# A change to a kernel

A Trainium2 kernel in raw Bass. Each change is traced through the code before it is run; then its result is given, and at the end why.

## The inputs

The reference program's inputs, by name, type and shape:

~~~text
L0_attn_x: float32 [4, 512, 128]
L0_attn_Wq: float32 [128, 128]
L0_attn_bq: float32 [128]
L0_attn_Wk: float32 [2, 128, 128]
L0_attn_bk: float32 [2, 128]
L0_attn_Wv: float32 [2, 128, 128]
L0_attn_bv: float32 [2, 128]
L0_attn_Wo: float32 [128, 128]
L0_attn_bo: float32 [128]
L0_attn_ln_g: float32 [128]
L0_attn_ln_b: float32 [128]
L0_ffn_gate_w: float32 [32, 128]
L0_ffn_gate_bias: float32 [32]
L0_ffn_expert_gate: float32 [32, 64, 128]
L0_ffn_expert_up: float32 [32, 64, 128]
L0_ffn_expert_down: float32 [32, 128, 64]
L0_ffn_shared_gate: float32 [128, 128]
L0_ffn_shared_up: float32 [128, 128]
L0_ffn_shared_down: float32 [128, 128]
L1_attn_W_up: float32 [128, 128]
L1_attn_W_v: float32 [128, 128]
L1_attn_W_proj: float32 [128, 128]
L1_attn_identity: float32 [128]
L1_attn_W_scan_raw: float32 [128, 128]
L1_ffn_gate_w: float32 [8, 128]
L1_ffn_gate_b: float32 [8]
L1_ffn_w1: float32 [8, 128, 512]
L1_ffn_b1: float32 [8, 512]
L1_ffn_w2: float32 [8, 512, 128]
L1_ffn_b2: float32 [8, 128]
~~~

## The kernel

This version passes the check below. Parts that the changes do not touch are left out, as marked.

~~~python
from contextlib import ExitStack
import numpy as np
import concourse.bass as bass
from concourse import mybir
F32 = mybir.dt.float32
BF16 = mybir.dt.bfloat16
F32R = mybir.dt.float32r
ALU = mybir.AluOpType
ACT = mybir.ActivationFunctionType
AX_X = mybir.AxisListType.X
P = 128
B, N = 4, 512
TB = N // P
NT = B * TB
E0, I0 = 32, 64
PAIRS = E0 * I0 // P
GROUPS, GE = 4, 8
TOP0 = 8
E1, H1 = 8, 512
HC = H1 // P
HEADS, HD = 16, 8
LANES, LD = 4, 32
LEVELS = 9
PAD = N // 2
LN_EPS = 1e-5
RMS_EPS = 1e-8
ROUTED = 2.5
FAR = -2.0 ** 127
EXP_LN = "natural_log_exp_and_others"
SHARED = 29 * 1024
CONSTS = 17
IDENT_READY = 3
POLAR = [(8.51425808, -25.281576, 18.7673094), (4.2570752, -3.16016629, 0.586476766),
# ... lines 34 to 38 left out
POLAR_PER_BATCH = len(POLAR) // B
UNITS = PAIRS + 1
HEAD = 6
def is_turn(i, peeled):
    return isinstance(i, int) and i == peeled
def turn_positions(i):
    return range(UNITS - HEAD if is_turn(i, -1) else 0, UNITS - HEAD if is_turn(i, B - 1) else UNITS)
def unit_at(i, p):
    u = (p + HEAD) % UNITS
    gated = i * PAIRS + (p + HEAD if p + HEAD < UNITS else p + HEAD - 1)
    return i * UNITS + (p + HEAD), u, gated
def pair_user(n, p):
    return n if p == 0 else n - 2 if p == 1 else n - 1
def ring_user(n, p):
    return n - 1 if p < 2 else n - 4 if p == 2 else n - 2
def after(engine, semaphore, value):
    if not isinstance(value, int) or value > 0:
        engine.wait_ge(semaphore, value)
def build(nc, x_d, cols_d, rows_d, gate0_bias_d, gate1_bias_d, attn_w_d, gate0_d, wg_d, wu_d, wd_d,
          scan_raw_d, l1_w_d, gate1_d, w1_d, b1_d, w2_d, b2_d, out_d):
    ctx = ExitStack()
    with ctx:
        def sb(name, shape, dt=F32):
            return ctx.enter_context(nc.sbuf_tensor(name, shape, dt))
        def sem(name):
            return ctx.enter_context(nc.semaphore(name))
        shared = sb("shared", [P, SHARED])
        used = {0: 0, 1: 0}
        def carve(layer, shape):
            size = int(np.prod(shape[1:]))
            v = shared[:, used[layer]:used[layer] + size]
            used[layer] += size
            assert used[layer] <= SHARED
            dims = "abcdef"[:len(shape) - 1]
            if len(dims) > 1:
                v = v.rearrange(f"p ({' '.join(dims)}) -> p {' '.join(dims)}", **dict(zip(dims, shape[1:])))
            return v
        bank = [ctx.enter_context(nc.psum_tensor(f"bank{k}", [P, 512], F32)) for k in range(8)]
# ... lines 77 to 86 left out
        l1_w = sb("l1_w", [P, 3, P])
        gate1_w = sb("gate1_w", [P, E1])
        w1 = sb("w1", [P, HC, P])
        b1 = sb("b1", [P, E1, HC])
        w2 = sb("w2", [P, HC, P])
        b2 = sb("b2", [E1, P])
# ... lines 93 to 102 left out
        xnT = sb("xnT", [P, B * N])
# ... lines 104 to 164 left out
        gate1 = sb("gate1", [P, NT, E1])
        xT = carve(1, [P, B, PAD + N])
        x_tok = carve(1, [P, B, TB, P])
        left_tok = carve(1, [P, B, TB, P])
        leftT = carve(1, [P, B, N])
        sumT = carve(1, [P, B, N])
        prod = carve(1, [P, 2, TB, LANES, LANES, LD])
        score = carve(1, [P, 2, TB, LANES, LANES])
        v_tok = carve(1, [P, 2, TB, P])
        smax = sb("smax", [P, 2, TB, LANES])
        ssub = carve(1, [P, 2, TB, LANES, LANES])
        sexp = carve(1, [P, 2, TB, LANES, LANES])
        ssum = sb("ssum", [P, 2, TB, LANES])
        mark = used[1]
        used[1] += 2048
# ... lines 180 to 183 left out
        emask = carve(1, [P, NT, E1])
        probs1 = carve(1, [P, NT, E1])
        used[1] = mark
        mix = carve(1, [P, 2, TB, LANES, LANES, LD])
        mix2 = carve(1, [P, 2, TB, LANES, 2, LD])
        z = carve(1, [P, 2, TB, P])
        z_sq = carve(1, [P, 2, TB, P])
        z_ss = sb("z_ss", [P, 2, TB, LANES])
        eps_ss = sb("eps_ss", [P, 2, TB, LANES])
        z_ms = sb("z_ms", [P, 2, TB, LANES])
        z_ln = sb("z_ln", [P, 2, TB, LANES])
        z_rs = sb("z_rs", [P, 2, TB, LANES])
        z_r = sb("z_r", [P, 2, TB, LANES])
        zn = carve(1, [P, TB, P])
        mark = used[1]
        gate1T = carve(1, [P, B * N])[0:E1]
        used[1] = mark
        hT = carve(1, [P, HC, N])
        b1_now = sb("b1_now", [P, HC])
        gate1_now = sb("gate1_now", [P, NT])
        acc = carve(1, [P, NT, P])
        qvT = leftT
        S = {}
        def s(name):
            if name not in S:
                S[name] = sem(name)
            return S[name]
        for name in (
            "ld_x0 ld_x1 ld_x2 ld_x3 ld_w1_0 ld_w1_1 ld_w1_2 ld_w1_3 ld_scan ld_small ld_l1 st_out const "
            "polar_const polar_sq_done polar_sum_mm polar_sum_cp polar_r_done polar_x0 ln_stat ln_var_done "
            "ln_pow ln_norm xnT_mm xnT_cp wfold wog_done borow_mm borow_cp gram_mm gram_cp m1_mm m1_cp st_mm "
            "st0_cp st_cp mq_mm mq_cp at_mm at_stat at_var at_pow at_norm atT_mm atT_cp so_mm so_cp logit_mm "
            "sig_done parts_done g0T_mm g0T_cp g_mm u_mm gb_mm silu_done gu_done h0_done dn_mm y0_silu y0T_mm "
            "sg_done x1_done polar_ai_done polar_a_mm polar_gx_cp polar_ab_done polar_a2_mm polar_b_done "
            "polar_x_mm polar_x_cp l1_stat l1_var l1_pow l1_norm x1T_mm x1T_cp log1_mm log1_cp lsub_done "
            "lexp_done gate1_done g1T_mm g1T_cp acc_mm uptok_mm pad_done state_mm xT_cp leftT_cp left_mm "
            "left_tok_cp sum_done prod_done last_prod score_done smax_done ssub_done sexp_done ssum_done v_mm "
            "v_cp mix_done last_mix mix2_done z_done zsq_done zss_done epsss_done zms_done zln_done zrs_done "
            "zr_done zn_done xtok_done ffn_up ffn_relu ffn_down ffn_acc qT_mm b1_now_done gate_now_done v1_mm "
            "v1_cp qv_done yp_mm gl1_done o_mul o_done route0_step route1_step ld_wd ld_wg ld_wu "
            "w_hi_done w_lo_done xnT_lo_done ld_w2 acc_done acc_zero ecmp_zero xnT_hi_cp "
        ).split():
            s(name)
        block = ctx.enter_context(nc.Block())
        @block.sync
        def _(sp):
# ... lines 230 to 240 left out
            sp.dma_start(wd[:], wd_d).then_inc(s("ld_wd"), 16)
            sp.dma_start(l1_w[:], l1_w_d).then_inc(s("ld_l1"), 16)
            sp.dma_start(gate1_w[:], gate1_d).then_inc(s("ld_l1"), 16)
            sp.dma_start(gate1_bias[:], gate1_bias_d.partition_broadcast(P)).then_inc(s("ld_l1"), 16)
            sp.dma_start(b1[:], b1_d).then_inc(s("ld_l1"), 16)
            sp.dma_start(b2[:], b2_d).then_inc(s("ld_l1"), 16)
            for c in range(HC):
                sp.dma_start(w1[:, c], w1_d[0, :, c]).then_inc(s(f"ld_w1_{c}"), 16)
# ... lines 249 to 262 left out
        def _(pool):
# ... lines 264 to 315 left out
            for b in range(B):
                g.tensor_scalar(xT[:, b, 0:PAD], ones[:, 0:1].broadcast_to([P, PAD]), cols[:, 3:4], 1.0,
                                ALU.mult, ALU.mult).then_inc(s("pad_done"), 1)
            g.memset(ecmp[:], 0.0).then_inc(s("ecmp_zero"), 1)
            g.memset(acc[:], 0.0).then_inc(s("acc_zero"), 1)
            def sum_inputs(k, b):
                pool.wait_ge(s("leftT_cp"), k + 1)
                g.tensor_tensor(sumT[:, b], leftT[:, b], xT[:, b, PAD:PAD + N],
                                ALU.add).then_inc(s("sum_done"), 1)
            def last_product(k, b):
                pool.wait_ge(s("left_tok_cp"), k + 1)
                pool.wait_ge(s("xtok_done"), k + 1)
                g.tensor_tensor(prod[:, b % 2, :, :, LANES - 1],
                                left_tok[:, b].rearrange("p j (l d) -> p j l d", l=LANES),
                                x_tok[:, b, :, (LANES - 1) * LD:].unsqueeze(2).broadcast_to([P, TB, LANES, LD]),
                                ALU.mult).then_inc(s("last_prod"), 1)
            def last_mix(k, b):
                pool.wait_ge(s("sexp_done"), k + 1)
                pool.wait_ge(s("v_cp"), k + 1)
                g.tensor_tensor(mix[:, b % 2, :, :, LANES - 1],
                                sexp[:, b % 2, :, :, LANES - 1].unsqueeze(3).broadcast_to([P, TB, LANES, LD]),
                                v_tok[:, b % 2, :, (LANES - 1) * LD:].unsqueeze(2).broadcast_to([P, TB, LANES, LD]),
                                ALU.mult).then_inc(s("last_mix"), 1)
            def halve_mix(k, b):
                pool.wait_ge(s("mix_done"), k + 1)
                pool.wait_ge(s("last_mix"), k + 1)
                g.tensor_tensor(mix2[:, b % 2].rearrange("p j l m d -> p (j l) (m d)"),
                                mix[:, b % 2, :, :, 0:2].rearrange("p j l m d -> p (j l) (m d)"),
                                mix[:, b % 2, :, :, 2:4].rearrange("p j l m d -> p (j l) (m d)"),
                                ALU.add).then_inc(s("mix2_done"), 1)
            def rms_factor(k, b):
                pool.wait_ge(s("zrs_done"), k + 1)
                g.tensor_tensor(z_r[:, b % 2], z_rs[:, b % 2], inv_lane[:], ALU.mult).then_inc(s("zr_done"), 1)
            def scale_z(k, b):
                pool.wait_ge(s("zr_done"), k + 1)
                g.tensor_tensor(zn[:].rearrange("p j (l d) -> p j l d", l=LANES),
                                z[:, b % 2].rearrange("p j (l d) -> p j l d", l=LANES),
                                z_r[:, b % 2].unsqueeze(3).broadcast_to([P, TB, LANES, LD]), ALU.mult).then_inc(s("zn_done"), 1)
            def new_state(k, b):
                pool.wait_ge(s("zn_done"), k + 1)
                g.tensor_tensor(x_tok[:, b], zn[:], left_tok[:, b], ALU.add).then_inc(s("xtok_done"), 1)
            def slot(k, b, this=True, before=True, before2=True, ahead=True):
                if before:
                    halve_mix(k - 1, (b - 1) % B)
                if before2:
                    rms_factor(k - 2, (b - 2) % B)
                    scale_z(k - 2, (b - 2) % B)
                    new_state(k - 2, (b - 2) % B)
                if ahead:
                    sum_inputs(k + 1, (b + 1) % B)
                    last_product(k + 1, (b + 1) % B)
                if this:
                    last_mix(k, b)
            def level(lev, first=False):
                for j in range(B):
                    slot(lev * B + (j + 1), (j + 1) % B, before2=not (first and j == 0))
# ... lines 372 to 385 left out
        def _(pe):
            def mm(out, lhsT, rhs, start=True, stop=True):
                return nc.tensor.matmul(out, lhsT, rhs, start=start, stop=stop)
            def tr(out, in_, idm=None):
                return nc.tensor.transpose(out, in_, ident[:] if idm is None else idm)
# ... lines 391 to 393 left out
            def tokens_to_channels0(b):
                pe.wait_ge(s("ln_norm"), b + 1)
                if b == 3:
                    pe.wait_ge(s("polar_sum_cp"), 1)
                for j in range(TB):
                    last = tr(bank[4 + b][:, j * P:(j + 1) * P], xn[:, b * TB + j, 0:P])
                last.then_inc(s("xnT_mm"), 1)
            def router_logits0(b):
                pe.wait_ge(s("xnT_cp"), b + 1)
                for t in range(b * TB, (b + 1) * TB):
                    last = mm(bank[3][:, t * E0:(t + 1) * E0], xnT[:, t * P:(t + 1) * P], gate0_w[:])
                last.then_inc(s("logit_mm"), 1)
# ... lines 406 to 458 left out
            def attention_to_channels(b):
                pe.wait_ge(s("at_norm"), b + 1)
                pe.wait_ge(s("g0T_cp"), b + 1)
                for j in range(TB):
                    last = tr(bank[4 + b][:, j * P:(j + 1) * P], attn_n[:, b * TB + j])
                last.then_inc(s("atT_mm"), 1)
            def attention_output(b):
                pe.wait_ge(s("atT_cp"), b + 1)
                for j in range(TB):
                    t = b * TB + j
                    mm(bank[b][:, j * P:(j + 1) * P], attn_nT[:, t * P:(t + 1) * P], wo_g[:], True, False)
                    last = mm(bank[b][:, j * P:(j + 1) * P], ones[0:1, :], borow[:], False, True)
                last.then_inc(s("so_mm"), 1)
# ... lines 472 to 482 left out
            def split_product(out, m, u, cols_):
                mm(out, wgu_hi[:, m, u], xnT_lo[:, cols_], True, False)
                mm(out, wgu_hi[:, m, u], xnT_hi[:, cols_], False, False)
                return mm(out, wgu_lo[:, m, u], xnT_hi[:, cols_], False, True)
            def down(n, u, third, batch):
                pe.wait_ge(s("h0_done"), n + 1)
                if u == 0:
                    after(pe, s("y0_silu"), batch)
                mm(bank[6][:], wd[:, u], h0[:, third], u == 0, u == UNITS - 1).then_inc(s("dn_mm"), 1)
# ... lines 492 to 507 left out
            def silu_y_tokens(i):
                pe.wait_ge(s("y0_silu"), i + 1)
                pe.wait_ge(s("polar_x_cp"), (i + 1) * POLAR_PER_BATCH)
                for j in range(TB):
                    last = tr(bank[7][:, j * P:(j + 1) * P], gl0T[:, j * P:(j + 1) * P])
                last.then_inc(s("y0T_mm"), 1)
# ... lines 514 to 537 left out
            def tokens_to_channels(b):
                pe.wait_ge(s("l1_norm"), b + 1)
                for j in range(TB):
                    last = tr(bank[4 + b][:, j * P:(j + 1) * P], xn1[:, b * TB + j])
                last.then_inc(s("x1T_mm"), 1)
            def scan_input(b):
                pe.wait_ge(s("x1T_cp"), b + 1)
                for j in range(TB):
                    t = b * TB + j
                    last = mm(bank[b][:, j * P:(j + 1) * P], xnT[:, t * P:(t + 1) * P], l1_w[:, 0])
                last.then_inc(s("uptok_mm"), 1)
# ... lines 549 to 554 left out
                scan_input(b)
            def router_logits():
                for t in range(NT):
                    last = mm(bank[7][:, t * E1:(t + 1) * E1], xnT[:, t * P:(t + 1) * P], gate1_w[:])
                last.then_inc(s("log1_mm"), 1)
            def gated_biases():
                for b in range(B):
                    for j in range(TB):
                        last = tr(bank[3 + b][0:E1, j * P:(j + 1) * P], gate1[:, b * TB + j])
                    last.then_inc(s("g1T_mm"), 1)
                for b in range(B):
                    pe.wait_ge(s("g1T_cp"), b + 1)
                    for j in range(TB):
                        t = b * TB + j
                        last = mm(bank[3 + b][:, j * P:(j + 1) * P], gate1T[:, t * P:(t + 1) * P], b2[:])
                    last.then_inc(s("acc_mm"), 1)
            def state_channels(k, b):
                pe.wait_ge(s("xtok_done"), k + 1)
                after(pe, s("xT_cp"), k)
                for j in range(TB):
                    last = tr(bank[0][:, j * P:(j + 1) * P], x_tok[:, b, j])
                last.then_inc(s("state_mm"), 1)
            def left_tokens(k, b):
                pe.wait_ge(s("leftT_cp"), k + 1)
                after(pe, s("prod_done"), k)
                for j in range(TB):
                    last = tr(bank[1][:, j * P:(j + 1) * P], leftT[:, b, j * P:(j + 1) * P])
                last.then_inc(s("left_mm"), 1)
            def values(k, b):
                pe.wait_ge(s("sum_done"), k + 1)
                after(pe, s("v_cp"), k)
                for j in range(TB):
                    last = mm(bank[2][:, j * P:(j + 1) * P], sumT[:, b, j * P:(j + 1) * P], polar_x[:])
                last.then_inc(s("v_mm"), 1)
            def expert_up(e, blk, c):
                if blk == 0:
                    pe.wait_ge(s(f"ld_w1_{c}"), e * 16 + 16)
                mm(bank[3 + c][:], w1[:, c], xnT[:, blk * N:(blk + 1) * N]).then_inc(s("ffn_up"), 1)
            def expert_down(e, blk, tiles):
                n = e * B + blk
                if 0 in tiles:
                    pe.wait_ge(s("ffn_relu"), (n + 1) * HC)
                    if blk == 0:
                        pe.wait_ge(s("ld_w2"), e * 16 + 16)
                    after(pe, s("ffn_acc"), n * TB)
                for j in tiles:
                    for c in range(HC):
                        last = mm(bank[7][:, j * P:(j + 1) * P], hT[:, c, j * P:(j + 1) * P],
                                  w2[:, c], c == 0, c == HC - 1)
                if TB - 1 in tiles:
                    last.then_inc(s("ffn_down"), 1)
            def slot(k, b, this=True, ahead=True, up=None, down=None, then=None):
                if ahead:
                    state_channels(k + 1, (b + 1) % B)
                if this:
                    values(k, b)
                if down:
                    expert_down(*down, range(0, TB // 2))
                if ahead:
                    left_tokens(k + 1, (b + 1) % B)
                if down:
                    expert_down(*down, range(TB // 2, TB))
                if then:
                    then()
                if up:
                    for c in range(HC):
                        expert_up(*up, c)
            def level(lev, last=False):
                for j in range(B):
                    up = (lev, j + 1) if j < B - 1 else None if last else (lev + 1, 0)
                    slot(lev * B + (j + 1), (j + 1) % B, up=up, down=(lev, j))
# ... lines 626 to 635 left out
            slot((LEVELS - 1) * B + 1, 1, then=gated_biases)
            slot((LEVELS - 1) * B + 2, 2)
            slot((LEVELS - 1) * B + 3, 3, ahead=False)
            pe.wait_ge(s("ffn_acc"), E1 * B * TB)
            pe.wait_ge(s("acc_done"), B)
            for b in range(B):
                mm(bank[4 + b][:], l1_w[:, 1], xnT[:, b * N:(b + 1) * N]).then_inc(s("v1_mm"), 1)
            pe.wait_ge(s("v_cp"), LEVELS * B)
            pe.wait_ge(s("prod_done"), LEVELS * B)
            def final_state(b):
                pe.wait_ge(s("xtok_done"), LEVELS * B + b + 1)
                for j in range(TB):
                    last = tr(bank[b][:, j * P:(j + 1) * P], x_tok[:, b, j])
                last.then_inc(s("qT_mm"), 1)
            def project(b):
                pe.wait_ge(s("qv_done"), b + 1)
                for j in range(TB):
                    last = mm(bank[b][:, j * P:(j + 1) * P], qvT[:, b, j * P:(j + 1) * P], l1_w[:, 2])
                last.then_inc(s("yp_mm"), 1)
# ... lines 655 to 660 left out
        def _(act):
            a = nc.scalar
            def root(out, in_, done, n, slot):
                log = ln_log[:, slot:slot + in_.shape[1]]
                a.activation(log, in_, ACT.Ln).then_inc(s(done), 1)
                act.wait_ge(s(done), 2 * n + 1)
                a.activation(out, log, ACT.Exp, scale=-0.5).then_inc(s(done), 1)
            def norm_roots(var, done, b, which):
                act.wait_ge(s(var), b + 1)
                root(ln_rstd[:, b * TB:(b + 1) * TB], ln_var[:, b * TB:(b + 1) * TB], done, b, which * NT + b * TB)
# ... lines 671 to 673 left out
            def channels_out0(b):
                act.wait_ge(s("xnT_mm"), b + 1)
                a.copy(xnT[:, b * N:(b + 1) * N], bank[4 + b][:]).then_inc(s("xnT_cp"), 1)
# ... lines 677 to 703 left out
            def attention_channels_out(b):
                act.wait_ge(s("atT_mm"), b + 1)
                a.copy(attn_nT[:, b * N:(b + 1) * N], bank[4 + b][:]).then_inc(s("atT_cp"), 1)
            def attention_out(b):
                act.wait_ge(s("so_mm"), b + 1)
                a.copy(s_tok[:, b * TB:(b + 1) * TB].rearrange("p j c -> p (j c)"), bank[b][:]).then_inc(s("so_cp"), 1)
# ... lines 710 to 721 left out
            def silu_y(b):
                act.wait_ge(s("dn_mm"), (b + 1) * UNITS)
                a.activation(gl0T[:], bank[6][:], ACT.Silu).then_inc(s("y0_silu"), 1)
            def turn(i):
                for p in turn_positions(i):
                    n, u, gated = unit_at(i, p)
                    if p == UNITS - HEAD + 2 and not is_turn(i, -1):
                        silu_y(i)
                    act.wait_ge(s("g_mm"), n + 1)
                    after(act, s("h0_done"), pair_user(n, p))
                    a.activation(silu_g[:, p % 2], bank[p % 2][:], ACT.Silu).then_inc(s("silu_done"), 1)
# ... lines 733 to 736 left out
            def channels_out(b):
                act.wait_ge(s("x1T_mm"), b + 1)
                a.copy(xnT[:, b * N:(b + 1) * N], bank[4 + b][:]).then_inc(s("x1T_cp"), 1)
            def scan_input_out(b):
                act.wait_ge(s("uptok_mm"), b + 1)
                a.copy(x_tok[:, b].rearrange("p j c -> p (j c)"), bank[b][:]).then_inc(s("xtok_done"), 1)
            a.preload_act_table_set(EXP_LN)
            for b in range(B - 1):
# ... lines 745 to 754 left out
            def router_exp():
                act.wait_ge(s("lsub_done"), 1)
                a.activation(lexp[:], lsub[:], ACT.Exp).then_inc(s("lexp_done"), 1)
            def gates_out():
                for b in range(B):
                    act.wait_ge(s("g1T_mm"), b + 1)
                    a.copy(gate1T[:, b * N:(b + 1) * N], bank[3 + b][0:E1, :]).then_inc(s("g1T_cp"), 1)
            act.wait_ge(s("pad_done"), B)
            def state_in(k, b, lev):
                act.wait_ge(s("state_mm"), k + 1)
                a.copy(xT[:, b, PAD:PAD + N], bank[0][:]).then_inc(s("xT_cp"), 1)
                act.wait_ge(s("xT_cp"), k + 1)
                a.copy(leftT[:, b], xT[:, b, bass.ds(PAD - (1 << lev), N)]).then_inc(s("leftT_cp"), 1)
            def left_out(k, b):
                act.wait_ge(s("left_mm"), k + 1)
                a.copy(left_tok[:, b].rearrange("p j c -> p (j c)"), bank[1][:]).then_inc(s("left_tok_cp"), 1)
            def values_out(k, b):
                act.wait_ge(s("v_mm"), k + 1)
                a.copy(v_tok[:, b % 2].rearrange("p j c -> p (j c)"), bank[2][:]).then_inc(s("v_cp"), 1)
            def expo(k, b):
                act.wait_ge(s("ssub_done"), k + 1)
                a.activation(sexp[:, b % 2], ssub[:, b % 2], ACT.Exp, scale=float(LD) ** -0.5).then_inc(s("sexp_done"), 1)
            def square(k, b):
                act.wait_ge(s("z_done"), k + 1)
                a.activation(z_sq[:, b % 2], z[:, b % 2], ACT.Square).then_inc(s("zsq_done"), 1)
            def rsqrt(k, b):
                act.wait_ge(s("zms_done"), k + 1)
                a.activation(z_ln[:, b % 2], z_ms[:, b % 2], ACT.Ln).then_inc(s("zln_done"), 1)
                act.wait_ge(s("zln_done"), k + 1)
                a.activation(z_rs[:, b % 2], z_ln[:, b % 2], ACT.Exp, scale=-0.5).then_inc(s("zrs_done"), 1)
            def relu(e, blk, c):
                act.wait_ge(s("ffn_up"), (e * B + blk) * HC + c + 1)
                after(act, s("ffn_down"), e * B + blk)
                a.activation(hT[:, c], bank[3 + c][:], ACT.Relu, bias=b1_now[:, c:c + 1]).then_inc(s("ffn_relu"), 1)
            def slot(k, b, lev_next, this=True, before=True, ahead=True, up=None, then=None):
                if ahead:
                    state_in(k + 1, (b + 1) % B, lev_next)
                if this:
                    values_out(k, b)
                if ahead:
                    left_out(k + 1, (b + 1) % B)
                if this:
                    expo(k, b)
                if before:
                    square(k - 1, (b - 1) % B)
                if then:
                    then()
                if up:
                    if up[1] == 0:
                        a.copy(b1_now[:], b1[:, bass.ds(up[0], 1)].rearrange("p e c -> p (e c)")).then_inc(s("b1_now_done"), 1)
                        act.wait_ge(s("b1_now_done"), up[0] + 1)
                    relu(*up, 0)
                    relu(*up, 1)
                if before:
                    rsqrt(k - 1, (b - 1) % B)
                if up:
                    relu(*up, 2)
                    relu(*up, 3)
            def level(lev, last=False):
                for j in range(B):
                    up = (lev, j + 1) if j < B - 1 else None if last else (lev + 1, 0)
                    slot(lev * B + (j + 1), (j + 1) % B, lev if j < 2 else lev + 1, up=up)
            state_in(0, 0, 0)
            channels_out(B - 1)
            left_out(0, 0)
# ... lines 820 to 824 left out
            top = LEVELS - 1
            slot(top * B + 1, 1, top, then=gates_out)
            slot(top * B + 2, 2, top)
            slot(top * B + 3, 3, top, ahead=False)
            for b in range(B):
                act.wait_ge(s("v1_mm"), b + 1)
                a.copy(sumT[:, b], bank[4 + b][:]).then_inc(s("v1_cp"), 1)
            slot(top * B + 4, 0, top, this=False, ahead=False)
            for b in range(B):
                act.wait_ge(s("acc_done"), b + 1)
                a.activation(acc[:, b * TB:(b + 1) * TB], acc[:, b * TB:(b + 1) * TB], ACT.Silu).then_inc(s("gl1_done"), 1)
        @block.vector
        def _(dve):
            v = nc.vector
            tt, ts, stt = v.tensor_tensor, v.tensor_scalar, v.scalar_tensor_tensor
            def layer_norm(b, src_tile, stat, var):
                t0 = b * TB
                for j in range(TB):
                    last = v.bn_stats(ln_stats[:, t0 + j], src_tile(t0 + j))
                last.then_inc(s(stat), 1)
                dve.wait_ge(s(stat), 2 * b + 1)
                for j in range(TB):
                    last = v.bn_aggr(ln_mv[:, t0 + j], ln_stats[:, t0 + j])
                last.then_inc(s(stat), 1)
                dve.wait_ge(s(stat), 2 * b + 2)
                ts(ln_var[:, t0:t0 + TB], ln_mv[:, t0:t0 + TB, 1], LN_EPS, None, ALU.add).then_inc(s(var), 1)
            def normalise(b, src_tile, out_tile, pow_, norm):
                t0 = b * TB
                dve.wait_ge(s(pow_), 2 * b + 2)
                for j in range(TB):
                    last = ts(out_tile(t0 + j), src_tile(t0 + j), ln_mv[:, t0 + j, 0:1], ln_rstd[:, t0 + j:t0 + j + 1],
                              ALU.subtract, ALU.mult)
                last.then_inc(s(norm), 1)
# ... lines 858 to 870 left out
            def state_out(b):
                dve.wait_ge(s("st_mm"), b + 1)
                stt(state0[:, b], bank[b][:, 0:P], 1.0 / (N * N), head_mask[:], ALU.mult, ALU.mult).then_inc(s("st0_cp"), 1)
            def state_out2(b):
                dve.wait_ge(s("st0_cp"), b + 1)
                tt(state[:, b], state0[:, b], bank[b][:, P:2 * P], ALU.mult).then_inc(s("st_cp"), 1)
# ... lines 877 to 949 left out
                def co(m):
                    return coef[:, bass.ds(n * 3 + m, 1)]
# ... lines 952 to 964 left out
            def add_to_x(i):
                dve.wait_ge(s("y0T_mm"), i + 1)
                tt(sg[:], s_tok[:, bass.ds(i * TB, TB)].rearrange("p j c -> p (j c)"), bank[7][:], ALU.mult).then_inc(s("sg_done"), 1)
                dve.wait_ge(s("sg_done"), i + 1)
                xi = x[:, bass.ds(i * TB, TB)].rearrange("p j c -> p (j c)")
                tt(xi, xi, sg[:], ALU.add).then_inc(s("x1_done"), 1)
# ... lines 971 to 1001 left out
            def routing1():
# ... lines 1003 to 1025 left out
                dve.wait_ge(s("route1_step"), 6)
                tt(probs1[:], lexp[:], lrec[:].unsqueeze(2).broadcast_to([P, NT, E1]), ALU.mult).then_inc(s("route1_step"), 1)
                dve.wait_ge(s("route1_step"), 7)
                dve.wait_ge(s("route1_step"), 5)
                tt(gate1[:], probs1[:], emask[:], ALU.mult).then_inc(s("gate1_done"), 1)
            def products(k, b):
                dve.wait_ge(s("left_tok_cp"), k + 1)
                left = bank[1][:].rearrange("p (j l d) -> p j l d", j=TB, l=LANES).unsqueeze(3)
                right = x_tok[:, b].rearrange("p j (m d) -> p j m d", m=LANES)[:, :, 0:LANES - 1].unsqueeze(2)
                tt(prod[:, b % 2, :, :, 0:LANES - 1], left.broadcast_to([P, TB, LANES, LANES - 1, LD]),
                   right.broadcast_to([P, TB, LANES, LANES - 1, LD]), ALU.mult).then_inc(s("prod_done"), 1)
            def add_lanes(k, b):
                dve.wait_ge(s("mix2_done"), k + 1)
                m = mix2[:, b % 2].rearrange("p j l m d -> p (j l) m d")
                tt(z[:, b % 2].rearrange("p j (l d) -> p (j l) d", l=LANES), m[:, :, 0], m[:, :, 1],
                   ALU.add).then_inc(s("z_done"), 1)
            def scores(k, b):
                dve.wait_ge(s("prod_done"), k + 1)
                dve.wait_ge(s("last_prod"), k + 1)
                v.tensor_reduce(score[:, b % 2], prod[:, b % 2], AX_X, ALU.add).then_inc(s("score_done"), 1)
            def score_max(k, b):
                dve.wait_ge(s("score_done"), k + 1)
                v.tensor_reduce(smax[:, b % 2], score[:, b % 2], AX_X, ALU.max).then_inc(s("smax_done"), 1)
            def softmax_shift(k, b):
                dve.wait_ge(s("smax_done"), k + 1)
                tt(ssub[:, b % 2], score[:, b % 2], smax[:, b % 2].unsqueeze(3).broadcast_to([P, TB, LANES, LANES]),
                   ALU.subtract).then_inc(s("ssub_done"), 1)
            def eps_term(k, b):
                dve.wait_ge(s("ssum_done"), k + 1)
                stt(eps_ss[:, b % 2], ssum[:, b % 2], RMS_EPS, ssum[:, b % 2], ALU.mult, ALU.mult).then_inc(s("epsss_done"), 1)
            def square_sum(k, b):
                dve.wait_ge(s("zsq_done"), k + 1)
                v.tensor_reduce(z_ss[:, b % 2], z_sq[:, b % 2].rearrange("p j (l d) -> p j l d", l=LANES), AX_X,
                                ALU.add).then_inc(s("zss_done"), 1)
            def mean_square(k, b):
                dve.wait_ge(s("epsss_done"), k + 1)
                dve.wait_ge(s("zss_done"), k + 1)
                stt(z_ms[:, b % 2], z_ss[:, b % 2], 1.0 / LD, eps_ss[:, b % 2], ALU.mult, ALU.add).then_inc(s("zms_done"), 1)
            def exp_sum(k, b):
                dve.wait_ge(s("sexp_done"), k + 1)
                v.tensor_reduce(ssum[:, b % 2], sexp[:, b % 2], AX_X, ALU.add).then_inc(s("ssum_done"), 1)
            def mix_values(k, b):
                dve.wait_ge(s("v_cp"), k + 1)
                values = v_tok[:, b % 2].rearrange("p j (m d) -> p j m d", m=LANES)[:, :, 0:LANES - 1].unsqueeze(2)
                tt(mix[:, b % 2, :, :, 0:LANES - 1],
                   sexp[:, b % 2, :, :, 0:LANES - 1].unsqueeze(4).broadcast_to([P, TB, LANES, LANES - 1, LD]),
                   values.broadcast_to([P, TB, LANES, LANES - 1, LD]), ALU.mult).then_inc(s("mix_done"), 1)
            def expert_gates(e, blk):
                if blk == 0:
                    v.tensor_copy(gate1_now[:], gate1[:, :, bass.ds(e, 1)].rearrange("p t e -> p (t e)")).then_inc(s("gate_now_done"), 1)
                    dve.wait_ge(s("gate_now_done"), e + 1)
            def expert_sum(e, blk, tiles):
                dve.wait_ge(s("ffn_down"), e * B + blk + 1)
                for j in tiles:
                    t = blk * TB + j
                    stt(acc[:, t], bank[7][:, j * P:(j + 1) * P], gate1_now[:, t:t + 1], acc[:, t],
                        ALU.mult, ALU.add).then_inc(s("ffn_acc"), 1)
            def slot(k, b, this=True, before=True, summed=None):
                prev = (k - 1, (b - 1) % B)
                if this:
                    products(k, b)
                if before:
                    eps_term(*prev)
                if this:
                    scores(k, b)
                if before:
                    add_lanes(*prev)
                if summed:
                    expert_gates(*summed)
                if this:
                    score_max(k, b)
                if summed:
                    expert_sum(*summed, range(0, 1))
                if this:
                    softmax_shift(k, b)
                if summed:
                    expert_sum(*summed, range(1, TB))
                if before:
                    square_sum(*prev)
                if this:
                    exp_sum(k, b)
                if before:
                    mean_square(*prev)
                if this:
                    mix_values(k, b)
            slot(0, 0, before=False)
            routing1()
            dve.wait_ge(s("gate1_done"), 1)
            dve.wait_ge(s("acc_zero"), 1)
            with dve.Fori(0, LEVELS - 1) as lev:
                for j in range(B):
                    slot(lev * B + (j + 1), (j + 1) % B, summed=(lev, j))
            for k in range(1, B):
                slot((LEVELS - 1) * B + k, k)
                if k == 2:
                    dve.wait_ge(s("ffn_acc"), E1 * B * TB)
                    for b in range(B):
                        dve.wait_ge(s("acc_mm"), b + 1)
                        ab = acc[:, b * TB:(b + 1) * TB].rearrange("p j c -> p (j c)")
                        tt(ab, ab, bank[3 + b][:], ALU.add).then_inc(s("acc_done"), 1)
            def gate_state(b):
                dve.wait_ge(s("v1_cp"), b + 1)
                dve.wait_ge(s("qT_mm"), b + 1)
                tt(qvT[:, b], sumT[:, b], bank[b][:], ALU.mult).then_inc(s("qv_done"), 1)
            gate_state(0)
            gate_state(1)
            slot(LEVELS * B, 0, this=False)
            def output(b):
                dve.wait_ge(s("yp_mm"), b + 1)
                dve.wait_ge(s("gl1_done"), b + 1)
                gb = acc[:, b * TB:(b + 1) * TB].rearrange("p j c -> p (j c)")
                tt(gb, bank[b][:], gb, ALU.mult).then_inc(s("o_mul"), 1)
                dve.wait_ge(s("o_mul"), b + 1)
                xb = x[:, b * TB:(b + 1) * TB].rearrange("p j c -> p (j c)")
                tt(xb, xb, gb, ALU.add).then_inc(s("o_done"), 1)
            gate_state(2)
            output(0)
# ... lines 1143 to 1145 left out
_OUT_SHAPE = (B, N, P)
def kernel(**inputs):
# ... lines 1148 to 1152 left out
    def experts_in(shared, experts):
        rows = np.concatenate([shared, experts.reshape(E0 * I0, P)]).reshape(PAIRS + 1, P, P)
        return rows.transpose(2, 0, 1)
# ... lines 1156 to 1178 left out
    for name, value in arrays.items():
        value = np.ascontiguousarray(value)
        feed[f"in_{name}"] = value
        args.append(nc.dram_tensor(f"in_{name}", value.shape, mybir.dt.from_np(value.dtype), kind="ExternalInput").ap())
    args.append(nc.dram_tensor("out", _OUT_SHAPE, F32, kind="ExternalOutput").ap())
# ... lines 1184 to 1186 left out
~~~

## The check

Each version is built for the chip and then run in the instruction-level simulator with its race detector on. The run must end, and the outputs must be finite and agree with the reference within bounds. A version can fail by a data race, a semaphore race, a deadlock, NaN or inf, wrong values, a read of memory that it has not written, or a refusal by the build. The simulator fills memory that was never written with NaN and refuses most reads of bytes that still belong to an earlier tile. The race detector takes semaphore waits and drains, with what follows from them, as order. Queue order serves between TensorE's matmuls and transposes, except in the row-tile case below; on another engine it does not order a compute instruction's write after an earlier compute instruction's read, whatever the distance. It also counts as data races, when nothing orders them, two engines on one PSUM bank and 32-partition quadrant, reads included; two matmuls from different row tiles of one tiling mode into one bank and quadrant; and two Pool instructions in which different Q7 cores both read or both write the same 16 partitions, the cores being counted from each operand's start partition. A wait on an engine's compute instruction covers its earlier compute instructions. Most reads of SBUF or PSUM bytes last written under another tensor's name are refused, padding included.

## Change 1, to the kernel above

~~~diff
--- before.py
+++ after.py
@@ -169,8 +169,8 @@
         leftT = carve(1, [P, B, N])
         sumT = carve(1, [P, B, N])
         prod = carve(1, [P, 2, TB, LANES, LANES, LD])
-        score = carve(1, [P, 2, TB, LANES, LANES])
-        v_tok = carve(1, [P, 2, TB, P])
+        score = bank[6][:, 0:2 * TB * LANES * LANES].rearrange("p (a j l m) -> p a j l m", a=2, j=TB, l=LANES)
+        v_last = carve(1, [P, 2, TB, LD])
         smax = sb("smax", [P, 2, TB, LANES])
         ssub = carve(1, [P, 2, TB, LANES, LANES])
         sexp = carve(1, [P, 2, TB, LANES, LANES])
@@ -187,9 +187,7 @@
         mix = carve(1, [P, 2, TB, LANES, LANES, LD])
         mix2 = carve(1, [P, 2, TB, LANES, 2, LD])
         z = carve(1, [P, 2, TB, P])
-        z_sq = carve(1, [P, 2, TB, P])
-        z_ss = sb("z_ss", [P, 2, TB, LANES])
-        eps_ss = sb("eps_ss", [P, 2, TB, LANES])
+        z_sq = carve(1, [P, 2, TB, LANES, LD + 1])
         z_ms = sb("z_ms", [P, 2, TB, LANES])
         z_ln = sb("z_ln", [P, 2, TB, LANES])
         z_rs = sb("z_rs", [P, 2, TB, LANES])
@@ -203,6 +201,8 @@
         gate1_now = sb("gate1_now", [P, NT])
         acc = carve(1, [P, NT, P])
         qvT = leftT
+        UP = (3, 4, 5, 3)
+        FREE = (3, 4, 5, 7)
         S = {}
         def s(name):
             if name not in S:
@@ -218,7 +218,7 @@
             "polar_x_mm polar_x_cp l1_stat l1_var l1_pow l1_norm x1T_mm x1T_cp log1_mm log1_cp lsub_done "
             "lexp_done gate1_done g1T_mm g1T_cp acc_mm uptok_mm pad_done state_mm xT_cp leftT_cp left_mm "
             "left_tok_cp sum_done prod_done last_prod score_done smax_done ssub_done sexp_done ssum_done v_mm "
-            "v_cp mix_done last_mix mix2_done z_done zsq_done zss_done epsss_done zms_done zln_done zrs_done "
+            "v_cp mix_done last_mix mix2_done z_done zsq_done zms_done zln_done zrs_done "
             "zr_done zn_done xtok_done ffn_up ffn_relu ffn_down ffn_acc qT_mm b1_now_done gate_now_done v1_mm "
             "v1_cp qv_done yp_mm gl1_done o_mul o_done route0_step route1_step ld_wd ld_wg ld_wu "
             "w_hi_done w_lo_done xnT_lo_done ld_w2 acc_done acc_zero ecmp_zero xnT_hi_cp "
@@ -334,7 +334,7 @@
                 pool.wait_ge(s("v_cp"), k + 1)
                 g.tensor_tensor(mix[:, b % 2, :, :, LANES - 1],
                                 sexp[:, b % 2, :, :, LANES - 1].unsqueeze(3).broadcast_to([P, TB, LANES, LD]),
-                                v_tok[:, b % 2, :, (LANES - 1) * LD:].unsqueeze(2).broadcast_to([P, TB, LANES, LD]),
+                                v_last[:, b % 2].unsqueeze(2).broadcast_to([P, TB, LANES, LD]),
                                 ALU.mult).then_inc(s("last_mix"), 1)
             def halve_mix(k, b):
                 pool.wait_ge(s("mix_done"), k + 1)
@@ -558,15 +558,16 @@
                     last = mm(bank[7][:, t * E1:(t + 1) * E1], xnT[:, t * P:(t + 1) * P], gate1_w[:])
                 last.then_inc(s("log1_mm"), 1)
             def gated_biases():
+                pe.wait_ge(s("ffn_acc"), E1 * B * TB)
                 for b in range(B):
                     for j in range(TB):
-                        last = tr(bank[3 + b][0:E1, j * P:(j + 1) * P], gate1[:, b * TB + j])
+                        last = tr(bank[FREE[b]][0:E1, j * P:(j + 1) * P], gate1[:, b * TB + j])
                     last.then_inc(s("g1T_mm"), 1)
                 for b in range(B):
                     pe.wait_ge(s("g1T_cp"), b + 1)
                     for j in range(TB):
                         t = b * TB + j
-                        last = mm(bank[3 + b][:, j * P:(j + 1) * P], gate1T[:, t * P:(t + 1) * P], b2[:])
+                        last = mm(bank[FREE[b]][:, j * P:(j + 1) * P], gate1T[:, t * P:(t + 1) * P], b2[:])
                     last.then_inc(s("acc_mm"), 1)
             def state_channels(k, b):
                 pe.wait_ge(s("xtok_done"), k + 1)
@@ -583,13 +584,16 @@
             def values(k, b):
                 pe.wait_ge(s("sum_done"), k + 1)
                 after(pe, s("v_cp"), k)
+                after(pe, s("mix_done"), k)
                 for j in range(TB):
                     last = mm(bank[2][:, j * P:(j + 1) * P], sumT[:, b, j * P:(j + 1) * P], polar_x[:])
                 last.then_inc(s("v_mm"), 1)
             def expert_up(e, blk, c):
                 if blk == 0:
                     pe.wait_ge(s(f"ld_w1_{c}"), e * 16 + 16)
-                mm(bank[3 + c][:], w1[:, c], xnT[:, blk * N:(blk + 1) * N]).then_inc(s("ffn_up"), 1)
+                if c == HC - 1:
+                    pe.wait_ge(s("ffn_relu"), (e * B + blk) * HC + 1)
+                mm(bank[UP[c]][:], w1[:, c], xnT[:, blk * N:(blk + 1) * N]).then_inc(s("ffn_up"), 1)
             def expert_down(e, blk, tiles):
                 n = e * B + blk
                 if 0 in tiles:
@@ -639,8 +643,9 @@
             pe.wait_ge(s("ffn_acc"), E1 * B * TB)
             pe.wait_ge(s("acc_done"), B)
             for b in range(B):
-                mm(bank[4 + b][:], l1_w[:, 1], xnT[:, b * N:(b + 1) * N]).then_inc(s("v1_mm"), 1)
+                mm(bank[FREE[b]][:], l1_w[:, 1], xnT[:, b * N:(b + 1) * N]).then_inc(s("v1_mm"), 1)
             pe.wait_ge(s("v_cp"), LEVELS * B)
+            pe.wait_ge(s("mix_done"), LEVELS * B)
             pe.wait_ge(s("prod_done"), LEVELS * B)
             def final_state(b):
                 pe.wait_ge(s("xtok_done"), LEVELS * B + b + 1)
@@ -758,7 +763,7 @@
             def gates_out():
                 for b in range(B):
                     act.wait_ge(s("g1T_mm"), b + 1)
-                    a.copy(gate1T[:, b * N:(b + 1) * N], bank[3 + b][0:E1, :]).then_inc(s("g1T_cp"), 1)
+                    a.copy(gate1T[:, b * N:(b + 1) * N], bank[FREE[b]][0:E1, :]).then_inc(s("g1T_cp"), 1)
             act.wait_ge(s("pad_done"), B)
             def state_in(k, b, lev):
                 act.wait_ge(s("state_mm"), k + 1)
@@ -770,22 +775,25 @@
                 a.copy(left_tok[:, b].rearrange("p j c -> p (j c)"), bank[1][:]).then_inc(s("left_tok_cp"), 1)
             def values_out(k, b):
                 act.wait_ge(s("v_mm"), k + 1)
-                a.copy(v_tok[:, b % 2].rearrange("p j c -> p (j c)"), bank[2][:]).then_inc(s("v_cp"), 1)
+                a.copy(v_last[:, b % 2], bank[2][:].rearrange("p (j c) -> p j c", j=TB)[:, :, (LANES - 1) * LD:]).then_inc(s("v_cp"), 1)
             def expo(k, b):
                 act.wait_ge(s("ssub_done"), k + 1)
                 a.activation(sexp[:, b % 2], ssub[:, b % 2], ACT.Exp, scale=float(LD) ** -0.5).then_inc(s("sexp_done"), 1)
             def square(k, b):
+                act.wait_ge(s("ssum_done"), k + 1)
+                a.activation(z_sq[:, b % 2, :, :, LD], ssum[:, b % 2], ACT.Square, scale=(LD * RMS_EPS) ** 0.5).then_inc(s("zsq_done"), 1)
                 act.wait_ge(s("z_done"), k + 1)
-                a.activation(z_sq[:, b % 2], z[:, b % 2], ACT.Square).then_inc(s("zsq_done"), 1)
+                a.activation(z_sq[:, b % 2, :, :, 0:LD], z[:, b % 2].rearrange("p j (l d) -> p j l d", l=LANES),
+                             ACT.Square).then_inc(s("zsq_done"), 1)
             def rsqrt(k, b):
                 act.wait_ge(s("zms_done"), k + 1)
-                a.activation(z_ln[:, b % 2], z_ms[:, b % 2], ACT.Ln).then_inc(s("zln_done"), 1)
+                a.activation(z_ln[:, b % 2], z_ms[:, b % 2], ACT.Ln, scale=1.0 / LD).then_inc(s("zln_done"), 1)
                 act.wait_ge(s("zln_done"), k + 1)
                 a.activation(z_rs[:, b % 2], z_ln[:, b % 2], ACT.Exp, scale=-0.5).then_inc(s("zrs_done"), 1)
             def relu(e, blk, c):
                 act.wait_ge(s("ffn_up"), (e * B + blk) * HC + c + 1)
                 after(act, s("ffn_down"), e * B + blk)
-                a.activation(hT[:, c], bank[3 + c][:], ACT.Relu, bias=b1_now[:, c:c + 1]).then_inc(s("ffn_relu"), 1)
+                a.activation(hT[:, c], bank[UP[c]][:], ACT.Relu, bias=b1_now[:, c:c + 1]).then_inc(s("ffn_relu"), 1)
             def slot(k, b, lev_next, this=True, before=True, ahead=True, up=None, then=None):
                 if ahead:
                     state_in(k + 1, (b + 1) % B, lev_next)
@@ -802,6 +810,8 @@
                 if up:
                     if up[1] == 0:
                         a.copy(b1_now[:], b1[:, bass.ds(up[0], 1)].rearrange("p e c -> p (e c)")).then_inc(s("b1_now_done"), 1)
+                        after(act, s("ffn_acc"), up[0] * (B * TB))
+                        a.copy(gate1_now[:], gate1[:, :, bass.ds(up[0], 1)].rearrange("p t e -> p (t e)")).then_inc(s("gate_now_done"), 1)
                         act.wait_ge(s("b1_now_done"), up[0] + 1)
                     relu(*up, 0)
                     relu(*up, 1)
@@ -828,7 +838,7 @@
             slot(top * B + 3, 3, top, ahead=False)
             for b in range(B):
                 act.wait_ge(s("v1_mm"), b + 1)
-                a.copy(sumT[:, b], bank[4 + b][:]).then_inc(s("v1_cp"), 1)
+                a.copy(sumT[:, b], bank[FREE[b]][:]).then_inc(s("v1_cp"), 1)
             slot(top * B + 4, 0, top, this=False, ahead=False)
             for b in range(B):
                 act.wait_ge(s("acc_done"), b + 1)
@@ -1050,29 +1060,20 @@
                 dve.wait_ge(s("smax_done"), k + 1)
                 tt(ssub[:, b % 2], score[:, b % 2], smax[:, b % 2].unsqueeze(3).broadcast_to([P, TB, LANES, LANES]),
                    ALU.subtract).then_inc(s("ssub_done"), 1)
-            def eps_term(k, b):
-                dve.wait_ge(s("ssum_done"), k + 1)
-                stt(eps_ss[:, b % 2], ssum[:, b % 2], RMS_EPS, ssum[:, b % 2], ALU.mult, ALU.mult).then_inc(s("epsss_done"), 1)
             def square_sum(k, b):
-                dve.wait_ge(s("zsq_done"), k + 1)
-                v.tensor_reduce(z_ss[:, b % 2], z_sq[:, b % 2].rearrange("p j (l d) -> p j l d", l=LANES), AX_X,
-                                ALU.add).then_inc(s("zss_done"), 1)
-            def mean_square(k, b):
-                dve.wait_ge(s("epsss_done"), k + 1)
-                dve.wait_ge(s("zss_done"), k + 1)
-                stt(z_ms[:, b % 2], z_ss[:, b % 2], 1.0 / LD, eps_ss[:, b % 2], ALU.mult, ALU.add).then_inc(s("zms_done"), 1)
+                dve.wait_ge(s("zsq_done"), 2 * k + 2)
+                v.tensor_reduce(z_ms[:, b % 2], z_sq[:, b % 2], AX_X, ALU.add).then_inc(s("zms_done"), 1)
             def exp_sum(k, b):
                 dve.wait_ge(s("sexp_done"), k + 1)
                 v.tensor_reduce(ssum[:, b % 2], sexp[:, b % 2], AX_X, ALU.add).then_inc(s("ssum_done"), 1)
             def mix_values(k, b):
                 dve.wait_ge(s("v_cp"), k + 1)
-                values = v_tok[:, b % 2].rearrange("p j (m d) -> p j m d", m=LANES)[:, :, 0:LANES - 1].unsqueeze(2)
+                values = bank[2][:].rearrange("p (j m d) -> p j m d", j=TB, m=LANES)[:, :, 0:LANES - 1].unsqueeze(2)
                 tt(mix[:, b % 2, :, :, 0:LANES - 1],
                    sexp[:, b % 2, :, :, 0:LANES - 1].unsqueeze(4).broadcast_to([P, TB, LANES, LANES - 1, LD]),
                    values.broadcast_to([P, TB, LANES, LANES - 1, LD]), ALU.mult).then_inc(s("mix_done"), 1)
             def expert_gates(e, blk):
                 if blk == 0:
-                    v.tensor_copy(gate1_now[:], gate1[:, :, bass.ds(e, 1)].rearrange("p t e -> p (t e)")).then_inc(s("gate_now_done"), 1)
                     dve.wait_ge(s("gate_now_done"), e + 1)
             def expert_sum(e, blk, tiles):
                 dve.wait_ge(s("ffn_down"), e * B + blk + 1)
@@ -1084,8 +1085,6 @@
                 prev = (k - 1, (b - 1) % B)
                 if this:
                     products(k, b)
-                if before:
-                    eps_term(*prev)
                 if this:
                     scores(k, b)
                 if before:
@@ -1104,8 +1103,6 @@
                     square_sum(*prev)
                 if this:
                     exp_sum(k, b)
-                if before:
-                    mean_square(*prev)
                 if this:
                     mix_values(k, b)
             slot(0, 0, before=False)
@@ -1122,7 +1119,7 @@
                     for b in range(B):
                         dve.wait_ge(s("acc_mm"), b + 1)
                         ab = acc[:, b * TB:(b + 1) * TB].rearrange("p j c -> p (j c)")
-                        tt(ab, ab, bank[3 + b][:], ALU.add).then_inc(s("acc_done"), 1)
+                        tt(ab, ab, bank[FREE[b]][:], ALU.add).then_inc(s("acc_done"), 1)
             def gate_state(b):
                 dve.wait_ge(s("v1_cp"), b + 1)
                 dve.wait_ge(s("qT_mm"), b + 1)
~~~

### Trace

1. Hunks, in order.
- `score` moves to bank 6, columns 0 to 127. `v_tok` becomes `v_last`, [P, 2, TB, LD].
- `z_sq` gains a 33rd column per lane. `z_ss` and `eps_ss` go.
- `UP = (3, 4, 5, 3)` and `FREE = (3, 4, 5, 7)` are added. Semaphores `zss_done` and `epsss_done` go.
- Pool `last_mix` reads `v_last`.
- PE: `gated_biases` gains a `ffn_acc` wait and uses `FREE`. `values` gains a `mix_done` wait. `expert_up` uses `UP` with an `ffn_relu` wait for c = 3. The v1 matmuls use `FREE`, and a `mix_done` wait is added before the final states.
- ACT: `gates_out`, the v1 copy and `relu` change banks. `values_out` copies only the last lane. `square` has two parts. `Ln` takes scale 1/LD. ACT now copies `gate1` into `gate1_now`.
- DVE: `eps_term` and `mean_square` go, and `square_sum` writes `z_ms`. `mix_values` reads bank 2. The `gate1_now` copy goes. `acc` is summed from `FREE` banks.

2. `score` in bank 6: 2·4·4·4 = 128 fp32, 512 of the bank's 2048 bytes. The Trainium skill's PSUM page allows VectorE fp32 writes, and at most one PSUM tensor input per VectorE instruction. `softmax_shift` takes `score` from PSUM and `smax` from SBUF, which is legal.
Does another engine still use bank 6? `tokens_to_channels(2)` writes it and ACT's `channels_out(2)` reads it. ACT then issues `channels_out(B - 1)` and `left_out(0, 0)`. DVE's `products(0, 0)` waits `left_tok_cp` >= 1 before `scores`, and that wait covers the earlier ACT copies. FFN, biases and v1 no longer name bank 6. Closed by `dve.wait_ge(s("left_tok_cp"), k + 1)`.

3. Bank 2: PE writes it, ACT copies its last lane, DVE reads the other three lanes.
ACT against DVE: `mix_values` waits `v_cp` k+1, so the two reads are ordered. PE against DVE: `values(k)` runs `after(pe, s("mix_done"), k)`. At k = 1 it waits for mix 0, at k = 17 for mix 16, at k = 35 for mix 34. The 36 slots 0 to 35 give 36 `mix_done`, and the added final wait asks for `LEVELS * B` = 36 before `final_state(2)`.
Does PE now wait in a circle? `mix_values(k-1)` ends DVE slot k-1, which needs `ffn_down` for n = k-2. PE issues that in its slot k-1, ahead of `values(k)`. No cycle.

4. `v_last` reuse by parity: ACT writes it for k while Pool read it for k-2. `values(k)` waits `sum_done` k+1. Pool issues `sum_inputs(k)` in slot k-1 after `halve_mix(k-2)`, which waits `last_mix` k-1. The old reader is therefore finished. The slice `(LANES - 1) * LD:` is columns 96 to 127, the same values as before.

5. RMS arithmetic: column 32 holds LD·1e-8·ssum², columns 0 to 31 hold z². Their sum scaled by 1/LD inside Ln is mean(z²) + 1e-8·ssum², equal to the old `z_ms`. `zsq_done` rises twice per k, and `2 * k + 2` is 2 at k = 0 and 72 at k = 35.
Is `ssum` overwritten too soon? `exp_sum(k)` waits `sexp_done` k+1. ACT issues `expo(k)` in slot k, after `square(k-2)` in slot k-1. `z_sq` for k follows `rsqrt(k-2)`, which waited for DVE's reduction. All are ordered.

6. Three up banks: c = 3 returns to bank 3. `expert_up` waits `ffn_relu` >= 4n+1, which is relu 0 of block n: 1 at n = 0, 69 at n = 17, 125 at n = 31. ACT reaches relu 0 without needing up-product 3, so there is no cycle. Product 0 of n+1 follows `expert_down(n)`, which waited for 4(n+1) relus, so relu 3 has left bank 3.

7. `gated_biases` now puts b = 3 on bank 7, the down bank. The wait `E1 * B * TB` = 128 covers the last `expert_sum`, n = 31, in DVE slot 32, while PE sits in slot 33. That slot's PE work is already issued. The v1 matmuls follow `acc_done` = 4. Bank numbers agree across PE, ACT and DVE.

8. `gate1_now` moves to ACT:
`after(act, s("ffn_acc"), up[0] * (B * TB))`
`a.copy(gate1_now[:], gate1[:, :, bass.ds(up[0], 1)]...)`
Middle trip, up[0] = 4: the wait is 64, the last sum of expert 3 (n = 15) in DVE slot 16. ACT is also in slot 16, after `expo(16)` and `square(15)`. DVE reaches the last of those sums after `softmax_shift(16)` and needs nothing later from ACT, and PE's down products for n = 15 precede its up products. No deadlock. The wait also covers DVE's old readers of `gate1_now` and its write of `gate1`. The last such trip, up[0] = 7, waits 112 likewise.

9. First trip, up[0] = 0: `after` has `value > 0` false for the integer 0, so nothing is waited for. Who has written `gate1`? The printed writer is DVE's `tt(gate1[:], probs1[:], emask[:], ALU.mult)` at the end of `routing1()`, issued after DVE's whole `slot(0, 0, before=False)`.
What can hold ACT back? In `slot` the waits before this copy are `state_mm`, `v_mm`, `left_mm`, `ssub_done`, and `lsub_done` if `router_exp` runs there as `then`. `ssub_done` comes before `routing1`. `lsub_done` comes before the exponential that `probs1` needs, so it too precedes `gate1`. No printed ACT line waits for `gate1_done`.

10. Can this trip fall elsewhere? PE's slot 1 runs `expert_down(0, 0)`, which needs four relus of block 0, and ACT's slot 1 already carries up = (0, 1). Block 0 must therefore be handled before ACT slot 1, among omitted lines 820 to 824. Those lines are unchanged.
The earlier code ordered the copy within DVE, by `dve.wait_ge(s("gate1_done"), 1)`. That wait still stands on DVE but does not bind ACT. `expert_gates` waits `gate_now_done`, which orders DVE after ACT's copy, not ACT after the gates.
Only a needless wait already sitting in the omitted lines would close this. On the printed lines, ACT's read of `gate1` and DVE's write are unordered.

11. What is met first? The unordered pair exists on every schedule. If ACT reads early, `gate1` has its own allocation with no earlier printed writer, so the bytes would be NaN and would reach `acc`. That is a consequence of the same missing order.

12. Weighing: the bank moves, the deferred epsilon and the new waits in steps 2 to 7 hold. The fault expected is the expert 0 gate copy on ACT, unordered with DVE's `gate1` write. The forecast is a data race, with NaN or a never-written read as the other faces of it. The remaining doubt is an unseen ACT wait in lines 820 to 824.

Verdict before the run: it fails with a data race (chance of passing: 13 in 100).

### Result

The version read memory that it had not written, or went out of bounds.

~~~text
RuntimeError: Attempt to read data for sbuf tensor gate1 (id: 51) accessed memory that's uninitialized
~~~

## Trying a fix

Steps 9 to 11 found it: the uninitialized tensor `gate1` is what ACT's new `gate1_now` copy reads for expert 0. ACT needs `gate1_done` at 1 before that copy; waiting there binds its only reader on ACT and leaves the copy on ACT.

~~~diff
--- before.py
+++ after.py
@@ -811,4 +811,5 @@
                     if up[1] == 0:
                         a.copy(b1_now[:], b1[:, bass.ds(up[0], 1)].rearrange("p e c -> p (e c)")).then_inc(s("b1_now_done"), 1)
+                        act.wait_ge(s("gate1_done"), 1)
                         after(act, s("ffn_acc"), up[0] * (B * TB))
                         a.copy(gate1_now[:], gate1[:, :, bass.ds(up[0], 1)].rearrange("p t e -> p (t e)")).then_inc(s("gate_now_done"), 1)
~~~

The wait puts DVE's single `gate1` write before every gate copy; later experts find it already met. The risk is a circle: `routing1` needs `router_exp`, and PE's third-bank wait needs relu 0, now behind the gates. In both slots `then` precedes `up`, so the likely order, with `router_exp` and `router_logits` issued first, is free of one. The left-out lines, and a fault hidden until now, are the remaining doubt. Chance of passing: 84 in 100.

The patched version passed the check.

The run confirms that the wait cures the unwritten read and closes no circle; the patched version was not run on a chip. The forecast's order of `router_exp` and `router_logits` is a guess at left-out lines. The copy stays on ACT. What is given up includes the chance for block 0's four relus, and PE's `c == HC - 1` product behind relu 0, to run before `gate1_done`. The change's other hunks were not tested alone.

## Why change 1 failed

The deciding rule is the check's refusal of a read of unwritten memory. Before the change, DVE ran the copy behind its own `dve.wait_ge(s("gate1_done"), 1)`, which does not bind ACT. A chip could be harmed too: the Trainium skill's architecture overview says engines run in parallel and synchronize only through semaphores, so ACT could take stale bytes as expert 0's gates (not run).

The trace in hindsight. Steps 9 and 10 found the right pair. Step 9's list of waits leaves out ACT's wait on its own `xT_cp`, and the waits of `square`, for which slot 0 has no earlier slot; neither changes the pair. Steps 11 and 12 ranked its outcomes wrongly: "the bytes would be NaN and would reach `acc`", then "a data race, with NaN or a never-written read as the other faces of it".

The check lists a read of unwritten memory as a failure of its own, so the read is refused before any NaN can reach `acc`.

The printed order also shows how far apart the two accesses are. After ACT's `expo(0)`, DVE still has `exp_sum`, `mix_values` and a `routing1` chain that waits for `route1_step` 7. Step 10 places block 0's work before ACT slot 1, likely in slot 0, though the call itself is left out. Even a wait on `lsub_done` precedes the exponential that feeds `gate1`. An early read was therefore likely, and `gate1` has no earlier printed writer, which points to a read of unwritten memory.

The values 64, 112 and 128 in steps 7 and 8 hold when recounted.

To carry over. When an operation moves to another engine, list the waits that stood before it on the old engine and check the first trip, where a helper such as `after` emits nothing for 0. If the unordered read has no earlier writer and the producer has a long chain left to run, forecast an unwritten read rather than a race.
